# A change to a kernel

A Trainium2 kernel in raw Bass. Each change is traced through the code before it is run; then its result is given, and at the end why.

## The inputs

From the reference program:

~~~python
kernel_name = 'mk_conv_seq_d2_conv_nchw256_r2_a24d8c'
~~~

The reference program's inputs, by name, type and shape:

~~~text
x: float32 [8, 128, 32, 32]
L0_conv_theta_w: float32 [128, 128]
L0_conv_theta_b: float32 [128]
L0_conv_phi_w: float32 [128, 128]
L0_conv_phi_b: float32 [128]
L0_conv_g_w: float32 [128, 128]
L0_conv_g_b: float32 [128]
L0_conv_wz_w: float32 [128, 128]
L0_conv_wz_b: float32 [128]
L0_conv_w: float32 []
L1_conv_Wq: float32 [16, 128]
L1_conv_bq: float32 [16]
L1_conv_Wk: float32 [16, 128]
L1_conv_bk: float32 [16]
L1_conv_Wv: float32 [128, 128]
L1_conv_bv: float32 [128]
L1_conv_gamma: float32 []
L1_conv_Wf: float32 [128, 256]
L1_conv_bf: float32 [128]
~~~

## The kernel

This version passes the check below. Parts that the changes do not touch are left out, as marked.

~~~python
from contextlib import ExitStack
import concourse.bass as bass
from concourse import mybir
B, C, N, CK = 8, 128, 1024, 16
P = 128
HALF = N // 2
TPB = HALF // P
KT = N // P
CPB = 4
ROW = 32
BLOCKS = []
for _i in range(B + 2):
    if _i < B:
        BLOCKS.append((0, _i, 0))
    _between = [(1, _i - 2, 1)] if 0 <= _i - 2 else []
    _second = [(0, _i, 1)] if _i < B else []
    BLOCKS += _second + _between if _i == B - 1 else _between + _second
    if 0 <= _i - 1 < B:
        BLOCKS.append((1, _i - 1, 0))
# ... lines 20 to 26 stand in the diff
    at = {k: ([], []) for k in range(LAST_STEP)}
    def put(k, when, *groups):
        at[k][when].extend(groups)
    for n in range(4):
        put(n, 1, ("g", 0, n))
    put(5, 0, ("theta", 1, 0))
    put(5, 1, ("theta", 1, 1))
# ... lines 34 to 88 left out
    put(t + 13, 0, ("f", B - 2, 1))
    put(t + 13, 1, ("v", B - 2, 3))
    put(t + 14, 1, ("y", B - 1, 1))
# ... lines 92 to 122 stand in the diff
SPLIT_X = {3: 1, 14: 2, **{LOOP_FROM + PERIOD * (i - 2) + 9: i + 1 for i in range(2, B - 1)}}
FETCH_X = {0: 0, 2: 1, **{LOOP_FROM + PERIOD * (i - 2) + 4: i for i in range(2, B)}}
KEEP_X = {1: 0, 5: 1, **{LOOP_FROM + PERIOD * (i - 2) + 8: i for i in range(2, B)}}
# ... lines 126 to 128 left out
W_K = W_Q + CK
W_COLS = 7 * P + 2 * CK
SPLIT_COLS = 5 * P
def build(nc, x, x_tiles, weights_t, columns, qk_bias, g_bias, gates, out, turned):
    f32, f32r = mybir.dt.float32, mybir.dt.float32r
    ALU, ACT, AX = mybir.AluOpType, mybir.ActivationFunctionType, mybir.AxisListType
    with ExitStack() as ctx:
        def sb(name, shape, dt=f32):
            return ctx.enter_context(nc.sbuf_tensor(name, shape, dt))
        def sem(name):
            return ctx.enter_context(nc.semaphore(name))
# ... lines 140 to 150 left out
        qk_b = sb("qk_b", [P, 3])
        gate = sb("gate", [P, 2])
        keep = sb("keep", [P, 2])
        ident = sb("ident", [P, P])
        ones = sb("ones", [P, P])
        ones_r = sb("ones_r", [P, P], f32r)
        warm = sb("warm", [P, 1])
        x_raw = sb("x_raw", [P, N])
        x_hi = sb("x_hi", [P, N], f32r)
        x_lo = sb("x_lo", [P, N], f32r)
        x_keep_0 = sb("x_keep_0", [P, N])
        x_keep = sb("x_keep", [P, N])
        theta_hi = sb("theta_hi", [P, N], f32r)
        theta_lo = sb("theta_lo", [P, N], f32r)
        phi_hi = sb("phi_hi", [P, N], f32r)
        phi_lo = sb("phi_lo", [P, N], f32r)
        proj_full = sb("proj_full", [P, 2, HALF])
        values_full = sb("values_full", [P, N])
        g_hi = sb("g_hi", [P, N], f32r)
        g_lo = sb("g_lo", [P, N], f32r)
        v_hi = sb("v_hi", [P, N], f32r)
        v_lo = sb("v_lo", [P, N], f32r)
        qk_op = [sb("qk_op_0", [P, N], f32r), sb("qk_op_1", [P, N], f32r)]
        k_op = [sb("k_op_0", [P, N], f32r), sb("k_op_1", [P, N], f32r)]
        qk_low = sb("qk_low", [P, HALF], f32r)
        fulls = sb("fulls", [P, FULLS, N])
        pt_hi = sb("pt_hi", [P, 2, KT, HALF], f32r)
        pt_lo = sb("pt_lo", [P, 2, KT, HALF], f32r)
        neg_max = sb("neg_max", [P, 16])
        log_sum = sb("log_sum", [P, 2, TPB])
        shift = sb("shift", [P, 2, TPB])
# ... lines 182 to 187 stand in the diff
        y_lo = sb("y_lo", [P, HALF], f32r)
        z_full = sb("z_full", [P, HALF])
        z_hi = sb("z_hi", [P, N], f32r)
        z_lo = sb("z_lo", [P, N], f32r)
        f_part = sb("f_part", [P, N])
# ... lines 193 to 208 stand in the diff
            return x_raw if b == B - 1 else x_keep_0 if b % 2 else f_part
        scores = ctx.enter_context(nc.psum_tensor("scores", [P, 2, N], f32))
        trans = ctx.enter_context(nc.psum_tensor("trans", [P, N], f32))
        accum = ctx.enter_context(nc.psum_tensor("accum", [P, HALF], f32))
        misc = ctx.enter_context(nc.psum_tensor("misc", [P, HALF], f32))
# ... lines 214 to 225 left out
        x_split = sem("x_split")
        x_fetched = sem("x_fetched")
        x_kept = sem("x_kept")
        scores_ready = sem("scores_ready")
        max_ready = sem("max_ready")
        probs_ready = sem("probs_ready")
        trans_ready = sem("trans_ready")
        pt_hi_ready = sem("pt_hi_ready")
        pt_lo_ready = sem("pt_lo_ready")
        pv_done = sem("pv_done")
        accum_drained = sem("accum_drained")
        r_inv_ready = sem("r_inv_ready")
        misc_ready = sem("misc_ready")
        misc_drained = sem("misc_drained")
        qk_hi_ready = sem("qk_hi_ready")
        k_cleared = sem("k_cleared")
        k_copied = [sem("k_copied_0"), sem("k_copied_1")]
        proj_split = sem("proj_split")
        first_ready = sem("first_ready")
# ... lines 245 to 257 stand in the diff
        shift_in = [sem("shift_in_0"), sem("shift_in_1")]
        late_scores_ready = sem("late_scores_ready")
        late_ready = sem("late_ready")
        late_hi_ready = sem("late_hi_ready")
        late_lo_ready = sem("late_lo_ready")
        stored = [sem("stored_0"), sem("stored_1")]
# ... lines 264 to 286 stand in the diff
            return each * (2 * b + h + 1)
        def projection(kind, b, h):
            return 8 * b + 4 * (kind == "phi") + 2 * h + 2
        def cols(h):
            return slice(h * HALF, (h + 1) * HALF)
        def f(ap):
            return ap.bitcast(f32)
        def steps(engine, emit):
            for k in range(LAST_STEP):
                emit(k)
        def full_of(fill):
# ... lines 298 to 312 stand in the diff
        def quarter_free(engine, kind, b, h):
            if kind == "g" and b == 1:
                engine.wait_ge(g_split, halves(0, h, 2))
            elif kind == "g" and b > 1:
                engine.wait_ge(v_split, halves(b - 2, h, 2))
            elif kind == "v" and b < B - 1:
                engine.wait_ge(g_split, halves(b + 1, h, 2))
            elif kind == "v":
                engine.wait_ge(v_split, halves(b - 1, h, 2))
        def value_quarter(quarter):
            full = values_full[:, :].rearrange("p (q n c) -> p q n c", q=4, n=2)
            main, cross = (misc[:, :].rearrange("p (n s c) -> p n s c", n=2, s=2)[:, :, s, :] for s in (0, 1))
# ... lines 325 to 331 stand in the diff
            for h in range(2):
                sp.dma_start(x_raw[:, cols(h)], x_tiles[0, :, cols(h)]).then_inc(x_first[h], 16)
            sp.dma_start(col[:, :], columns).then_inc(small_loaded, 16)
            sp.dma_start(qk_b[:, :], qk_bias).then_inc(small_loaded, 16)
            sp.dma_start(gate[:, :], gates.partition_broadcast(P)).then_inc(small_loaded, 16)
            sp.dma_start(g_bias_rows[:, :], g_bias.partition_broadcast(P)).then_inc(small_loaded, 16)
            sp.dma_start(w_all[:, 2 * P:W_COLS], weights_t[:, 2 * P:W_COLS]).then_inc(rest_loaded, 16)
            def emit(k):
# ... lines 340 to 343 left out
                if k in FETCH_X:
                    b = FETCH_X[k]
                    if b == 1:
                        sp.wait_ge(x_fetched, 16)
                    if b >= 2:
                        sp.wait_ge(misc_drained, groups(("z", b - 1, 1)))
                    dst = x_keep_0 if b == 0 else x_keep
# ... lines 351 to 358 stand in the diff
                    _, b, h = BLOCKS[gb]
                    rows = turned[b, h]
                    for pair in range(2):
                        if k == TPB * gb + 3 + 2 * pair:
                            sp.wait_ge(shift_split, 3 * pairs(gb, pair))
                            sp.dma_start(rows[pair].rearrange("r t p -> p (r t)"), shift_parts[:, h, pair, :, :].rearrange("p r t -> p (r t)"),
                                         allow_slow_non_contiguous=True).then_inc(shift_out[pair], 16)
# ... lines 366 to 381 stand in the diff
                nc.tensor.matmul(dst, hi_l, hi_r, start=True, stop=False)
                nc.tensor.matmul(dst, hi_l, lo_r, start=False, stop=False)
                return nc.tensor.matmul(dst, lo_l, hi_r, start=False, stop=True)
            def unit_scores(k):
                layer, b, h = BLOCKS[k // TPB]
                t = k % TPB
                if k >= 2:
                    pe.wait_ge(probs_ready, units(k - 2))
                if t == 0 and layer == 0:
# ... lines 391 to 397 stand in the diff
                    if t == 0 and layer == 0 and half == 1:
                        pe.wait_ge(proj_split, projection("phi", b, 1))
                    dst = scores[:, k % 2, cols(half)]
                    if layer == 0:
                        queries = slice((TPB * h + t) * P, (TPB * h + t + 1) * P)
                        (t_hi, t_lo), (p_hi, p_lo) = theta_of(b), phi_of(b)
# ... lines 404 to 423 stand in the diff
                    last.then_inc(trans_ready, 1)
            def late_scores(gb, j):
                _, b, h = BLOCKS[gb]
                pe.wait_ge(shift_in[h], 16 * (b + 1))
# ... lines 428 to 453 stand in the diff
                if ORDER[group]:
                    pe.wait_ge(misc_drained, ORDER[group])
                if kind in ("theta", "phi"):
                    w0 = W_THETA if kind == "theta" else W_PHI
                    pe.wait_ge(x_split, 2 * (b + 1))
                    last = three(misc[:, :], w_hi[:, w0:w0 + P], w_lo[:, w0:w0 + P], x_hi[:, cols(h)], x_lo[:, cols(h)])
                elif kind in ("g", "v"):
# ... lines 461 to 468 left out
                    for n in range(2):
# ... lines 470 to 472 left out
                        last = nc.tensor.matmul(misc[:, c0:c0 + P], m_lo[:, tile], w[:, 0, :], start=False, stop=True)
                elif kind == "y":
                    pe.wait_ge(accum_drained, drained(block_index(0, b, h)))
                    for n in range(4):
                        last = nc.tensor.transpose(misc[:, n * P:(n + 1) * P], ut[:, h, n * P:(n + 1) * P], ident[:, :])
                elif kind == "z":
                    pe.wait_ge(y_split, halves(b, h, 2))
                    last = three(misc[:, :], w_hi[:, W_Z:W_Z + P], w_lo[:, W_Z:W_Z + P], y_hi[:, :], y_lo[:, :])
                elif kind == "qk":
                    if (b, h) == (0, 0):
                        pe.wait_ge(wqk_split, 2)
                    pe.wait_ge(z_split, halves(b, h, 2))
                    last = three(misc[:, :], wqk_hi[:, :], wqk_lo[:, :], z_hi[:, cols(h)], z_lo[:, cols(h)])
# ... lines 486 to 491 stand in the diff
                    last = nc.tensor.matmul(misc[:, P:P + 1], w_all[:, W_F1:W_F1 + P], col[:, 3:4],
                                            start=True, stop=True)
                last.then_inc(misc_ready, 1)
            pe.wait_ge(consts_ready, 2)
            for _ in range(WARM_UP):
                nc.tensor.matmul(misc[:, :], ones_r[:, :], ones_r[:, :].unsqueeze(1).broadcast_to([P, 4, P]),
# ... lines 498 to 504 left out
            def emit(k):
# ... lines 506 to 510 left out
                before, after = SCHEDULE[k]
                for group in before:
                    small(group)
                for gb in range(len(BLOCKS)):
                    for c in range(CPB):
                        if VALUE_STEPS[gb][c] == k:
                            value_chunk(gb, c)
                for group in after:
# ... lines 519 to 525 stand in the diff
        def _(act):
            act.dma_start(w_all[:, 0:2 * P], weights_t[:, 0:2 * P]).then_inc(weights_loaded, 16)
            act.wait_ge(consts_ready, 1)
            nc.scalar.preload_act_table_set("natural_log_exp_and_others")
            nc.scalar.activation(warm[:, :], ones[:, 0:1], ACT.Exp)
            for h in range(2):
                act.wait_ge(x_first[h], 16)
                nc.scalar.activation(x_hi[:, cols(h)], x_raw[:, cols(h)], ACT.Copy).then_inc(x_first_hi, 1)
            act.wait_ge(small_loaded, 64)
            for n, (h, i) in enumerate(((0, 0), (0, 1), (1, 0), (1, 1))):
                act.wait_ge(first_ready, n + 1)
                hi, _ = theta_of(0) if i == 0 else phi_of(0)
                nc.scalar.activation(hi[:, cols(h)], scores[:, i, cols(h)], ACT.Identity,
                                     bias=col[:, i:i + 1]).then_inc(first_hi, 1)
# ... lines 540 to 553 stand in the diff
            def pair_log(gb, pair):
                at = slice(2 * pair, 2 * pair + 2)
                act.wait_ge(probs_ready, units(TPB * gb + 2 * pair + 1))
                if pairs(gb, pair) > 4:
                    act.wait_ge(shift_split, 3 * (pairs(gb, pair) - 4))
                nc.scalar.activation(log_sum[:, BLOCKS[gb][2], at], row_sum[:, slot(gb), at], ACT.Ln).then_inc(log_ready, 1)
            def unit_hi(k):
                gb, t = divmod(k, TPB)
                for bank in range(2):
                    act.wait_ge(trans_ready, banks(k, bank))
                    if t == 0 and bank == 0:
                        side_free(act, gb)
                    nc.scalar.activation(pt_hi[:, side(gb), 4 * bank:4 * bank + 4, t * P:(t + 1) * P],
                                         trans[:, cols(bank)].rearrange("p (n q) -> p n q", n=4),
                                         ACT.Copy).then_inc(pt_hi_ready, 1)
            def late_exp(gb, j):
                act.wait_ge(late_scores_ready, late(gb, j))
                full_free(act, ("late", gb, j))
# ... lines 572 to 578 stand in the diff
                    quarter, main, _ = value_quarter(h)
                    if h % 2 == 0:
                        quarter_free(act, kind, b, h // 2)
                    nc.scalar.activation(quarter, main, ACT.Copy).then_inc(v_copied, 1)
                    return
                if kind in ("theta", "phi"):
                    c = 0 if kind == "theta" else 1
                    if projection(kind, b, h) > 4:
                        act.wait_ge(proj_split, projection(kind, b, h) - 4)
                    nc.scalar.activation(proj_full[:, h, :], misc[:, :], ACT.Identity,
                                         bias=col[:, c:c + 1]).then_inc(misc_drained, 1)
# ... lines 590 to 602 stand in the diff
                nc.scalar.activation(dst[:, :], dst[:, :], ACT.Identity, scale=keep[:, 0:1],
                                     bias=keep[:, 1:2]).then_inc(x_kept, 1)
            def emit(k):
                gb = drained_block(k)
                if gb is not None and BLOCKS[gb][0] == 0:
                    _, b, h = BLOCKS[gb]
                    act.wait_ge(pv_done, chunks(gb, CPB - 1))
                    if b > 0:
                        act.wait_ge(misc_ready, groups(("y", b - 1, h)))
# ... lines 612 to 618 stand in the diff
                    gb, t = divmod(k - 1, TPB)
                    if gb in LATE and t % 2:
# ... lines 621 to 629 left out
        def _(dve):
# ... lines 631 to 638 left out
            for h in range(2):
                dve.wait_ge(x_first_hi, h + 1)
                nc.vector.tensor_tensor(x_lo[:, cols(h)], x_raw[:, cols(h)], f(x_hi[:, cols(h)]),
                                        ALU.subtract).then_inc(x_split, 1)
            dve.wait_ge(small_loaded, 64)
            for n, (h, i) in enumerate(((0, 0), (0, 1), (1, 0), (1, 1))):
                dve.wait_ge(first_hi, n + 1)
# ... lines 646 to 655 stand in the diff
                for column in (0, 2):
                    nc.vector.tensor_scalar(qk_b[0:4 * CK, column:column + 1], qk_b[0:4 * CK, column:column + 1], CK ** -0.5,
                                            None, ALU.mult).then_inc(consts_ready, 1)
                dve.wait_ge(wqk_made, 1)
                for side, w0, scale in ((0, W_Q, CK ** -0.5), (1, W_K, 1.0)):
                    for n in range(3):
                        nc.vector.tensor_scalar(wqk[:, side, n, :], w_all[:, w0:w0 + CK], scale, None,
# ... lines 663 to 670 stand in the diff
            def unit_max(k):
                dve.wait_ge(scores_ready, units(k))
                if k >= 16:
                    gb = k // TPB - 4
                    if gb in LATE:
                        dve.wait_ge(shift_split, 3 * pairs(gb, 1))
                    dve.wait_ge(probs_ready, units(k - 16))
                nc.vector.tensor_reduce(neg_max[:, k % 16:k % 16 + 1], scores[:, k % 2, :], AX.X, ALU.max,
                                        negate=True).then_inc(max_ready, 1)
            def unit_lo(k):
                gb, t = divmod(k, TPB)
                for bank in range(2):
                    dve.wait_ge(pt_hi_ready, banks(k, bank))
                    if t == 0 and bank == 0:
                        side_free(dve, gb)
                    at = (slice(None), side(gb), slice(4 * bank, 4 * bank + 4), slice(t * P, (t + 1) * P))
                    nc.vector.tensor_tensor(pt_lo[at], trans[:, cols(bank)].rearrange("p (n q) -> p n q", n=4),
# ... lines 688 to 705 stand in the diff
                four = misc[:, :].rearrange("p (n c) -> p n c", n=4)
                if kind in ("g", "v"):
# ... lines 708 to 732 left out
                else:
                    nc.vector.scalar_tensor_tensor(f_bias[:, :], misc[:, P:P + 1], gate[:, 1:2], col[:, 4:5],
                                                   ALU.mult, ALU.add).then_inc(setup_done, 1)
                    nc.vector.tensor_scalar(wv[:, :], misc[:, 0:P], gate[:, 1:2], None,
                                            ALU.mult).then_inc(misc_drained, 1)
                    dve.wait_ge(misc_drained, groups(group))
                    nc.vector.tensor_copy(wv_parts[:, 0, :], wv[:, :]).then_inc(wv_split, 1)
                    dve.wait_ge(wv_split, 1)
                    nc.vector.tensor_tensor(wv_parts[:, 1, :], wv[:, :], f(wv_parts[:, 0, :]), ALU.subtract).then_inc(wv_split, 1)
            def emit(k):
# ... lines 743 to 775 stand in the diff
        @block.gpsimd
        def _(pool):
            nc.gpsimd.memset(ident[:, :], 0.0).then_inc(ident_ready, 1)
            def round_to(hi, full):
                return nc.gpsimd.tensor_copy(hi, full)
# ... lines 781 to 819 left out
            def split_v(b, h):
                pool.wait_ge(misc_drained, groups(("v", b, 2 * h + 1)))
                if b > 0:
                    last = (0, 0, 1) if b == 1 else (0, b, 1) if b == B - 1 else (1, b - 2, 1)
                    pool.wait_ge(pv_done, chunks(block_index(*last), CPB - 1))
                hi, lo = v_of(b)
                parts(values_full[:, cols(h)], hi[:, cols(h)], lo[:, cols(h)], v_split, halves(b, h, 2))
            def split_shift(gb, pair):
                at, n = slice(2 * pair, 2 * pair + 2), 3 * pairs(gb, pair)
# ... lines 829 to 832 left out
                hi, lo = shift_parts[:, BLOCKS[gb][2], pair, 0, :], shift_parts[:, BLOCKS[gb][2], pair, 1, :]
                nc.gpsimd.tensor_tensor(shift[:, BLOCKS[gb][2], at], neg_max[:, k:k + 2], log_sum[:, BLOCKS[gb][2], at],
                                        ALU.subtract).then_inc(shift_split, 1)
                pool.wait_ge(shift_split, n - 2)
                nc.gpsimd.tensor_copy(hi.bitcast(f32r), shift[:, BLOCKS[gb][2], at]).then_inc(shift_split, 1)
                pool.wait_ge(shift_split, n - 1)
# ... lines 839 to 848 stand in the diff
                for gb in LATE:
                    for pair in range(2):
                        if k == TPB * gb + 3 + 2 * pair:
# ... lines 852 to 859 stand in the diff
            nc.gpsimd.affine_select(out=ident[:, :], in_=ident[:, :], compare_op=ALU.not_equal, fill=1.0, base=0,
                                    pattern=[[-1, P]], channel_multiplier=1).then_inc(ident_ready, 1)
            rest = slice(2 * P, SPLIT_COLS)
            pool.wait_ge(rest_loaded, 16)
            nc.gpsimd.tensor_copy(w_hi[:, rest], w_all[:, rest]).then_inc(rest_split, 1)
# ... lines 865 to 879 left out
    qk = np.zeros((P, 3), np.float32)
    for side, bias, low in ((0, a(L1_conv_bq), 1), (4 * CK, a(L1_conv_bk), 2)):
# ... lines 882 to 902 left out
    turned = nc.dram_tensor("turned", (B, 2, 2, 2, 2, P), mybir.dt.float32, kind="Internal").ap()
# ... lines 904 to 906 left out
~~~

## The check

Each version is built for the chip and then run in the instruction-level simulator with its race detector on. The run must end, and the outputs must be finite and agree with the reference within bounds. A version can fail by a data race, a semaphore race, a deadlock, NaN or inf, wrong values, a read of memory that it has not written, or a refusal by the build. The simulator fills memory that was never written with NaN and refuses most reads of bytes that still belong to an earlier tile.

## Change 1, to the kernel above

~~~diff
--- before.py
+++ after.py
@@ -20,7 +20,7 @@
 UNITS = TPB * len(BLOCKS)
 PERIOD = 16
 LOOP_FROM = 20
-LAST_STEP = UNITS + 11
+LAST_STEP = UNITS + 5
 def block_index(layer, b, h):
     return BLOCKS.index((layer, b, h))
 def _schedule():
@@ -92,31 +92,37 @@
     put(t + 15, 1, ("qk", B - 1, 0))
     put(t + 17, 0, ("z", B - 1, 1))
     put(t + 17, 1, ("f", B - 1, 0))
+    put(t + 17, 1, ("r", B - 3, 1))
     put(t + 18, 1, ("qk", B - 1, 1))
+    put(t + 19, 1, ("r", B - 2, 0))
     for n in range(4):
         put(t + 20 + n, 1, ("v", B - 1, n))
+    put(t + 24, 1, ("r", B - 2, 1))
     put(t + 25, 1, ("f", B - 1, 1))
+    put(t + 27, 1, ("r", B - 1, 0))
+    put(t + 30, 1, ("r", B - 1, 1))
     return at
 SCHEDULE = _schedule()
 ORDER = {}
 for _k in range(LAST_STEP):
     for _g in SCHEDULE[_k][0] + SCHEDULE[_k][1]:
         ORDER[_g] = len(ORDER)
-LATE_STEPS = {gb: tuple(TPB * gb + 9 + j for j in range(CPB)) for gb in range(len(BLOCKS)) if BLOCKS[gb][0] == 1}
-LATE_STEPS.update({24: (109, 110, 111, 112), 27: (116, 117, 118, 119), 28: (120, 121, 122, 123),
-                   29: (124, 125, 126, 127), 30: (128, 129, 130, 131), 31: (132, 133, 134, 135)})
-VALUE_STEPS = [tuple(TPB * gb + (14 if BLOCKS[gb][0] else 6) + c for c in range(CPB)) for gb in range(len(BLOCKS))]
-VALUE_STEPS[0], VALUE_STEPS[1] = (6, 6, 7, 7), (10, 10, 11, 11)
-VALUE_STEPS[24], VALUE_STEPS[27], VALUE_STEPS[28] = (114, 115, 116, 117), (118, 119, 120, 121), (122, 123, 124, 125)
-VALUE_STEPS[29], VALUE_STEPS[30], VALUE_STEPS[31] = (126, 127, 128, 129), (130, 131, 132, 133), (134, 135, 136, 137)
+LATE = [gb for gb in range(len(BLOCKS)) if BLOCKS[gb][0] == 1 and gb <= 24]
+TURNED = [gb for gb in range(len(BLOCKS)) if gb not in LATE]
+LATE_STEPS = {gb: tuple(TPB * gb + 9 + j for j in range(CPB)) for gb in LATE}
+LATE_STEPS[24] = (110, 111, 112, 113)
+HURRIED = {0: (6, 6, 7, 7), 1: (10, 10, 11, 11), 24: (114, 114, 115, 115), 27: (116, 116, 117, 117), 30: (126, 126, 127, 127), 31: (128, 128, 130, 131)}
+VALUE_STEPS = [HURRIED.get(gb, tuple(TPB * gb + (14 if gb in LATE else 6) + c for c in range(CPB))) for gb in range(len(BLOCKS))]
+ASIDE = 24
 VALUE_ORDER = sorted(range(len(BLOCKS)), key=lambda gb: VALUE_STEPS[gb])
-FIRST = [gb for gb in range(len(BLOCKS)) if BLOCKS[gb][0] == 0]
-LATE = [gb for gb in range(len(BLOCKS)) if BLOCKS[gb][0] == 1]
+SIDES = [gb for gb in VALUE_ORDER if gb != ASIDE]
+R_STEPS = {TPB * gb + 6: gb for gb in TURNED if BLOCKS[gb][0] == 1 and gb != 27}
+R_STEPS[116] = 27
 FILLS = []
 for _k in range(LAST_STEP):
     FILLS += [("late", gb, j) for gb in LATE for j in range(CPB) if LATE_STEPS[gb][j] == _k]
-    if 0 <= _k - 1 < UNITS and (_k - 1) // TPB in FIRST:
-        FILLS.append(("first", _k - 1))
+    if 0 <= _k - 1 < UNITS and (_k - 1) // TPB in TURNED:
+        FILLS.append(("turned", _k - 1))
 FULLS = 3
 SPLIT_V = {k: (b, n // 2) for k in range(LAST_STEP) for kind, b, n in SCHEDULE[k][0] + SCHEDULE[k][1]
            if kind == "v" and n % 2 == 1}
@@ -182,6 +188,8 @@
         shift_parts = sb("shift_parts", [P, 2, 2, 2, 2])
         row_sum = sb("row_sum", [P, 4, TPB])
         r_inv = sb("r_inv", [P, 4, TPB])
+        r_hi = sb("r_hi", [P, TPB], f32r)
+        r_lo = sb("r_lo", [P, TPB])
         ut = sb("ut", [P, 2, HALF])
         y_full = sb("y_full", [P, HALF])
         y_hi = sb("y_hi", [P, HALF], f32r)
@@ -193,16 +201,13 @@
         o_sb = sb("o_sb", [P, N])
         g_hi_0 = sb("g_hi_0", [P, N], f32r)
         g_lo_0 = sb("g_lo_0", [P, N], f32r)
+        diag_hi, diag_lo, r_rows = x_hi[:, 0:HALF], x_lo[:, 0:HALF], proj_full[:, 0, :]
         def theta_of(b):
             return (v_hi, v_lo) if b == 0 else (theta_hi, theta_lo)
         def phi_of(b):
             return (z_hi, z_lo) if b == 0 else (phi_hi, phi_lo)
         def g_of(b):
             return (g_hi_0, g_lo_0) if b == 0 else (g_hi, g_lo)
-        def qk_of(b):
-            return theta_hi if b == B - 1 else qk_op[b % 2]
-        def k_of(b):
-            return phi_hi if b == B - 1 else k_op[b % 2]
         def v_of(b):
             return (g_hi, g_lo) if b == B - 1 else (g_hi_0, g_lo_0) if b % 2 else (v_hi, v_lo)
         def f_of(b):
@@ -245,13 +250,17 @@
         first_hi = sem("first_hi")
         x_first = [sem("x_first_0"), sem("x_first_1")]
         x_first_hi = sem("x_first_hi")
+        r_split = sem("r_split")
         keep_made = sem("keep_made")
+        diag_ready = sem("diag_ready")
         g_biased = sem("g_biased")
         v_copied = sem("v_copied")
         g_split = sem("g_split")
         v_split = sem("v_split")
         y_split = sem("y_split")
         z_split = sem("z_split")
+        last_scaled = sem("last_scaled")
+        out_ready = sem("out_ready")
         log_ready = sem("log_ready")
         shift_split = sem("shift_split")
         shift_out = [sem("shift_out_0"), sem("shift_out_1")]
@@ -264,23 +273,38 @@
         def units(k):
             return k + 1
         def banks(k, bank):
-            return 2 * (TPB * FIRST.index(k // TPB) + k % TPB) + bank + 1
+            return 2 * (TPB * TURNED.index(k // TPB) + k % TPB) + bank + 1
         def late(gb, j):
             return CPB * LATE.index(gb) + j + 1
         def pairs(gb, pair):
             return 2 * LATE.index(gb) + pair + 1
         def sums(gb):
-            return FIRST.index(gb) + 1
+            return TURNED.index(gb) + 1
+        def turned_second(gb):
+            return sum(1 for n in TURNED if BLOCKS[n][0] == 1 and n <= gb)
         def drained(gb):
             return VALUE_ORDER.index(gb) + 1
         def chunks(gb, c):
             return CPB * VALUE_ORDER.index(gb) + c + 1
         def side(gb):
-            return VALUE_ORDER.index(gb) % 2
+            return SIDES.index(gb) % 2
         def side_free(engine, gb):
-            n = VALUE_ORDER.index(gb)
+            n = SIDES.index(gb)
             if n >= 2:
-                engine.wait_ge(pv_done, CPB * (n - 1))
+                engine.wait_ge(pv_done, chunks(SIDES[n - 2], CPB - 1))
+        def pair_tiles(gb, j):
+            if gb == ASIDE:
+                tiles = ((theta_hi, theta_lo), (phi_hi, phi_lo), (x_hi, x_lo), (g_hi, g_lo))[j]
+                return tuple(tile[:, :] for tile in tiles)
+            return tuple(pt[:, side(gb), 2 * j:2 * j + 2, :].rearrange("p n q -> p (n q)") for pt in (pt_hi, pt_lo))
+        def pair_free(engine, gb, j):
+            if gb == ASIDE and j < 2:
+                engine.wait_ge(scores_ready, units(TPB * block_index(0, B - 1, 1) + TPB - 1))
+            elif gb == ASIDE:
+                engine.wait_ge(*((misc_ready, groups(("g", B - 1, 3))) if j == 2 else
+                                 (pv_done, chunks(block_index(0, B - 1, 1), CPB - 1))))
+            elif j == 0:
+                side_free(engine, gb)
         def groups(group):
             return ORDER[group] + 1
         def halves(b, h, each=1):
@@ -298,15 +322,19 @@
             return FILLS.index(fill) % FULLS
         def full_free(engine, fill):
             n = FILLS.index(fill) - FULLS
-            if n >= 0 and FILLS[n][0] == "first":
+            if n >= 0 and FILLS[n][0] == "turned":
                 engine.wait_ge(trans_ready, banks(FILLS[n][1], 1))
             elif n >= 0:
                 engine.wait_ge(late_lo_ready, late(*FILLS[n][1:]))
         def late_fills(k):
-            return [(gb, j) for kind, gb, *rest in FILLS if kind == "late" for j in rest if LATE_STEPS[gb][j] == k]
+            return [(gb, j) for gb in LATE for j in range(CPB) if LATE_STEPS[gb][j] == k]
         def slot(gb):
             layer, _, h = BLOCKS[gb]
             return 2 * layer + h
+        def last_result(pair):
+            return scores[:, 0, pair * HALF:pair * HALF + 2 * P]
+        def last_cols(pair):
+            return slice(HALF + pair * 2 * P, HALF + (pair + 1) * 2 * P)
         def drained_block(k):
             ended = [gb for gb in range(len(BLOCKS)) if VALUE_STEPS[gb][-1] == k - 1]
             return ended[0] if ended else None
@@ -325,7 +353,7 @@
             return full[:, quarter, :, :], main, cross
         def summed_block(k):
             gb, off = divmod(k - 5, TPB)
-            return gb if off == 0 and gb in FIRST else None
+            return gb if off == 0 and gb in TURNED else None
         block = ctx.enter_context(nc.Block())
         @block.sync
         def _(sp):
@@ -351,8 +379,9 @@
                     sp.dma_start(dst[:, :], x[b]).then_inc(x_fetched, 16)
                 for kind, b, h in SCHEDULE[k][0] + SCHEDULE[k][1]:
                     if kind == "qk":
-                        both, keys = qk_of(b), k_of(b)
-                        sp.wait_ge(k_cleared, 6 if b == B - 1 else 4)
+                        both, keys = qk_op[b % 2], k_op[b % 2]
+                        if b == 0 or b == 1:
+                            sp.wait_ge(k_cleared, 4)
                         sp.wait_ge(misc_drained, groups((kind, b, h)))
                         sp.dma_start(f(keys[0:3 * CK, cols(h)]), f(both[4 * CK:7 * CK, cols(h)])).then_inc(k_copied[h], 16)
                 for gb in LATE:
@@ -366,16 +395,25 @@
                     if k == TPB * gb + 7:
                         for pair in range(2):
                             sp.wait_ge(shift_out[pair], 16 * (LATE.index(gb) + 1))
-                        sp.dma_start(f(qk_of(b)[3 * CK:3 * CK + 2, cols(h)]).rearrange("r (q c) -> r q c", q=2),
+                        sp.dma_start(f(qk_op[b % 2][3 * CK:3 * CK + 2, cols(h)]).rearrange("r (q c) -> r q c", q=2),
                                      rows.rearrange("q r t p -> r q (t p)")).then_inc(shift_in[h], 16)
                 gb = drained_block(k)
-                if gb is not None and BLOCKS[gb][0] == 1:
+                if gb in LATE:
                     _, b, h = BLOCKS[gb]
                     sp.wait_ge(accum_drained, drained(gb))
                     sp.dma_start(out[b, :, cols(h)], o_sb[:, cols(h)]).then_inc(stored[h], 16)
+                elif gb is not None and BLOCKS[gb][0] == 1:
+                    _, b, h = BLOCKS[gb]
+                    sp.wait_ge(out_ready, turned_second(gb))
+                    if gb < len(BLOCKS) - 1:
+                        sp.dma_start(out[b, :, cols(h)], o_sb[:, cols(h)]).then_inc(stored[h], 16)
+                    else:
+                        sp.dma_start(out[b, :, last_cols(0)], o_sb[:, last_cols(0)]).then_inc(stored[h], 16)
+                        sp.wait_ge(out_ready, turned_second(gb) + 1)
+                        sp.dma_start(out[b, :, last_cols(1)], o_sb[:, last_cols(1)]).then_inc(stored[h], 16)
             steps(sp, emit)
             sp.wait_ge(stored[0], 16 * B)
-            sp.wait_ge(stored[1], 16 * B)
+            sp.wait_ge(stored[1], 16 * (B + 1))
         @block.tensor
         def _(pe):
             def three(dst, hi_l, lo_l, hi_r, lo_r):
@@ -391,7 +429,7 @@
                     pe.wait_ge(proj_split, projection("phi", b, 0))
                 if t == 0 and layer == 1:
                     pe.wait_ge(misc_drained, groups(("qk", b, 1)))
-                    pe.wait_ge(k_cleared, 6 if b == B - 1 else 4)
+                    pe.wait_ge(k_cleared, 4)
                     for half in range(2):
                         pe.wait_ge(k_copied[half], 16 * (b + 1))
                 for half in range(2):
@@ -404,20 +442,20 @@
                         last = three(dst, t_hi[:, queries], t_lo[:, queries], p_hi[:, cols(half)], p_lo[:, cols(half)])
                     else:
                         q0 = h * HALF + t * P
-                        last = nc.tensor.matmul(dst, qk_of(b)[:, q0:q0 + P], k_of(b)[:, cols(half)],
+                        last = nc.tensor.matmul(dst, qk_op[b % 2][:, q0:q0 + P], k_op[b % 2][:, cols(half)],
                                                 start=True, stop=True)
                 last.then_inc(scores_ready, 1)
             def trans_free(fill, bank):
                 n = FILLS.index(fill) - 1
-                if n >= 0 and FILLS[n][0] == "first":
+                if n >= 0 and FILLS[n][0] == "turned":
                     pe.wait_ge(pt_lo_ready, banks(FILLS[n][1], bank))
                 elif n >= 0 and bank == 0:
                     pe.wait_ge(late_ready, late(*FILLS[n][1:]))
             def unit_transposes(k):
                 pe.wait_ge(probs_ready, units(k))
-                full = full_of(("first", k))
+                full = full_of(("turned", k))
                 for bank in range(2):
-                    trans_free(("first", k), bank)
+                    trans_free(("turned", k), bank)
                     for n in range(4 * bank, 4 * bank + 4):
                         last = nc.tensor.transpose(trans[:, n * P:(n + 1) * P], fulls[:, full, n * P:(n + 1) * P],
                                                    ident[:, :])
@@ -428,26 +466,36 @@
                 for bank in range(2):
                     trans_free(("late", gb, j), bank)
                     tile = slice((2 * j + bank) * P, (2 * j + bank + 1) * P)
-                    last = nc.tensor.matmul(trans[:, cols(bank)], k_of(b)[:, tile], qk_of(b)[:, cols(h)],
+                    last = nc.tensor.matmul(trans[:, cols(bank)], k_op[b % 2][:, tile], qk_op[b % 2][:, cols(h)],
                                             start=True, stop=True)
                 last.then_inc(late_scores_ready, 1)
             def value_chunk(gb, c):
                 layer, b, h = BLOCKS[gb]
                 hi, lo = g_of(b) if layer == 0 else v_of(b)
-                if layer == 1:
+                last_block = gb == len(BLOCKS) - 1
+                if gb in LATE:
                     pe.wait_ge(late_lo_ready, late(gb, c))
                 if c == 0:
-                    if layer == 0:
+                    if gb in TURNED and not last_block:
                         pe.wait_ge(pt_lo_ready, banks(TPB * gb + TPB - 1, 1))
                     pe.wait_ge(g_split if layer == 0 else v_split, halves(b, 1, 2))
-                    if drained(gb) > 1:
+                    if drained(gb) > 1 and not last_block:
                         pe.wait_ge(accum_drained, drained(gb) - 1)
-                for n in range(2 * c, 2 * c + 2):
+                tiles, queries = range(2 * c, 2 * c + 2), slice(0, HALF)
+                if last_block:
+                    pair, part = divmod(c, 2)
+                    pe.wait_ge(pt_lo_ready, banks(TPB * gb + 2 * pair + 1, part))
+                    tiles, queries = range(4 * part, 4 * part + 4), slice(pair * 2 * P, (pair + 1) * 2 * P)
+                dst = last_result(pair) if last_block else accum[:, :]
+                for n in tiles:
                     tile = slice(n * P, (n + 1) * P)
-                    p_hi, p_lo = pt_hi[:, side(gb), n, :], pt_lo[:, side(gb), n, :]
-                    nc.tensor.matmul(accum[:, :], hi[:, tile], p_hi, start=(n == 0), stop=False)
-                    nc.tensor.matmul(accum[:, :], hi[:, tile], p_lo, start=False, stop=False)
-                    last = nc.tensor.matmul(accum[:, :], lo[:, tile], p_hi, start=False, stop=(n == KT - 1))
+                    if gb == ASIDE:
+                        p_hi, p_lo = (part[:, cols(n % 2)] for part in pair_tiles(gb, n // 2))
+                    else:
+                        p_hi, p_lo = pt_hi[:, side(gb), n, queries], pt_lo[:, side(gb), n, queries]
+                    nc.tensor.matmul(dst, hi[:, tile], p_hi, start=(n == 0), stop=False)
+                    nc.tensor.matmul(dst, hi[:, tile], p_lo, start=False, stop=False)
+                    last = nc.tensor.matmul(dst, lo[:, tile], p_hi, start=False, stop=(n == KT - 1))
                 last.then_inc(pv_done, 1)
             def small(group):
                 kind, b, h = group
@@ -486,6 +534,10 @@
                 elif kind == "f":
                     last = three(misc[:, :], w_hi[:, W_F2:W_F2 + P], w_lo[:, W_F2:W_F2 + P],
                                  z_hi[:, cols(h)], z_lo[:, cols(h)])
+                elif kind == "r":
+                    pe.wait_ge(diag_ready, 2 * turned_second(block_index(1, b, h)))
+                    nc.tensor.matmul(misc[:, :], ones_r[:, :], diag_hi, start=True, stop=False)
+                    last = nc.tensor.matmul(misc[:, :], ones_r[:, :], diag_lo, start=False, stop=True)
                 else:
                     pe.wait_ge(consts_ready, 4)
                     nc.tensor.matmul(misc[:, 0:P], w_all[:, W_V:W_V + P], w_all[:, W_F1:W_F1 + P], start=True, stop=True)
@@ -519,7 +571,7 @@
                     small(group)
                 for gb, j in late_fills(k):
                     late_scores(gb, j)
-                if 0 <= k - 1 < UNITS and (k - 1) // TPB in FIRST:
+                if 0 <= k - 1 < UNITS and (k - 1) // TPB in TURNED:
                     unit_transposes(k - 1)
             steps(pe, emit)
         @block.scalar
@@ -540,14 +592,16 @@
             def unit_exp(k):
                 gb, t = divmod(k, TPB)
                 act.wait_ge(max_ready, units(k))
-                if gb in FIRST:
-                    full_free(act, ("first", k))
-                    if t == 0 and sums(gb) > 2:
-                        act.wait_ge(r_inv_ready, sums(gb) - 2)
-                    result = fulls[:, full_of(("first", k)), :]
+                if t == 0:
+                    before = [n for n in range(gb) if slot(n) == slot(gb)]
+                    if before and before[-1] in TURNED:
+                        act.wait_ge(r_inv_ready, sums(before[-1]))
+                    elif before:
+                        act.wait_ge(log_ready, pairs(before[-1], 1))
+                if gb in TURNED:
+                    full_free(act, ("turned", k))
+                    result = fulls[:, full_of(("turned", k)), :]
                 else:
-                    if t == 0 and pairs(gb, 0) > 4:
-                        act.wait_ge(log_ready, pairs(gb, 0) - 3)
                     result = scores[:, k % 2, :]
                 nc.scalar.activation(result, scores[:, k % 2, :], ACT.Exp, bias=neg_max[:, k % 16:k % 16 + 1],
                                      accum_out=row_sum[:, slot(gb), t:t + 1]).then_inc(probs_ready, 1)
@@ -572,7 +626,7 @@
                 nc.scalar.activation(fulls[:, full_of(("late", gb, j)), :], trans[:, :], ACT.Exp).then_inc(late_ready, 1)
             def small(group):
                 kind, b, h = group
-                if kind not in ("theta", "phi", "v", "qk", "f"):
+                if kind not in ("theta", "phi", "v", "qk", "f", "r"):
                     return
                 act.wait_ge(misc_ready, groups(group))
                 if kind == "v":
@@ -590,13 +644,17 @@
                 elif kind == "qk":
                     nc.scalar.activation(qk_low[:, :], misc[:, :], ACT.Identity, scale=qk_b[:, 1:2],
                                          bias=qk_b[:, 2:3]).then_inc(qk_hi_ready, 1)
-                else:
+                elif kind == "f":
                     if b > 1 and b != B - 1:
                         act.wait_ge(accum_drained, drained(block_index(1, b - 2, h)))
                     if (b, h) == (0, 0):
                         act.wait_ge(setup_done, 1)
                     nc.scalar.activation(f_of(b)[:, cols(h)], misc[:, :], ACT.Identity,
                                          bias=f_bias[:, :]).then_inc(misc_drained, 1)
+                else:
+                    if (b, h) == (5, 1):
+                        act.wait_ge(proj_split, projection("phi", B - 1, 1))
+                    nc.scalar.activation(r_rows, misc[:, :], ACT.Copy).then_inc(misc_drained, 1)
             def keep_x(b):
                 act.wait_ge(x_fetched, 16 * (b + 1))
                 dst = x_keep_0 if b == 0 else x_keep
@@ -612,7 +670,7 @@
                     nc.scalar.activation(ut[:, h, :], accum[:, :], ACT.Copy).then_inc(accum_drained, 1)
                 for gb, j in late_fills(k - 1):
                     late_exp(gb, j)
-                if 0 <= k - 2 < UNITS and (k - 2) // TPB in FIRST:
+                if 0 <= k - 2 < UNITS and (k - 2) // TPB in TURNED:
                     unit_hi(k - 2)
                 if 0 <= k - 1 < UNITS:
                     unit_exp(k - 1)
@@ -646,10 +704,6 @@
                 hi, lo = theta_of(0) if i == 0 else phi_of(0)
                 nc.vector.scalar_tensor_tensor(lo[:, cols(h)], scores[:, i, cols(h)], col[:, i:i + 1], f(hi[:, cols(h)]),
                                                ALU.add, ALU.subtract).then_inc(proj_split, 2)
-            def clear_keys(keys, n):
-                nc.vector.memset(keys[:, :].bitcast(f32), 0.0).then_inc(k_cleared, 1)
-                dve.wait_ge(k_cleared, 2 * n + 1)
-                nc.vector.memset(keys[2 * CK:4 * CK, :].bitcast(f32), 1.0).then_inc(k_cleared, 1)
             def late_setup():
                 dve.wait_ge(rest_loaded, 16)
                 dve.wait_ge(consts_ready, 2)
@@ -663,8 +717,10 @@
                                                 ALU.mult).then_inc(wqk_made, 1)
                 dve.wait_ge(wqk_made, 7)
                 flat = wqk[:, :, :, :].rearrange("p s n c -> p (s n c)")
-                for n in range(2):
-                    clear_keys(k_op[n], n)
+                for n, keys in enumerate(k_op):
+                    nc.vector.memset(keys[:, :].bitcast(f32), 0.0).then_inc(k_cleared, 1)
+                    dve.wait_ge(k_cleared, 2 * n + 1)
+                    nc.vector.memset(keys[2 * CK:4 * CK, :].bitcast(f32), 1.0).then_inc(k_cleared, 1)
                 nc.vector.tensor_copy(wqk_hi[:, :], flat).then_inc(wqk_split, 1)
                 dve.wait_ge(wqk_split, 1)
                 nc.vector.tensor_tensor(wqk_lo[:, :], flat, f(wqk_hi[:, :]), ALU.subtract).then_inc(wqk_split, 1)
@@ -688,18 +744,16 @@
                                             f(pt_hi[at]), ALU.subtract).then_inc(pt_lo_ready, 1)
             def late_lo(gb, j):
                 dve.wait_ge(late_hi_ready, late(gb, j))
-                if j == 0:
-                    side_free(dve, gb)
-                at = (slice(None), side(gb), slice(2 * j, 2 * j + 2), slice(0, HALF))
-                nc.vector.tensor_tensor(pt_lo[at], fulls[:, full_of(("late", gb, j)), :].rearrange("p (n q) -> p n q", n=2),
-                                        f(pt_hi[at]), ALU.subtract).then_inc(late_lo_ready, 1)
+                pair_free(dve, gb, j)
+                hi, lo = pair_tiles(gb, j)
+                nc.vector.tensor_tensor(lo, fulls[:, full_of(("late", gb, j)), :], f(hi), ALU.subtract).then_inc(late_lo_ready, 1)
             def small(group):
                 kind, b, h = group
-                if kind in ("theta", "phi", "f"):
+                if kind in ("theta", "phi", "f", "r"):
                     return
                 if kind == "qk":
                     dve.wait_ge(qk_hi_ready, halves(b, h))
-                    nc.vector.scalar_tensor_tensor(qk_of(b)[:, cols(h)], misc[:, :], qk_b[:, 0:1], f(qk_low[:, :]),
+                    nc.vector.scalar_tensor_tensor(qk_op[b % 2][:, cols(h)], misc[:, :], qk_b[:, 0:1], f(qk_low[:, :]),
                                                    ALU.add, ALU.subtract).then_inc(misc_drained, 1)
                     return
                 dve.wait_ge(misc_ready, groups(group))
@@ -743,33 +797,49 @@
                 gb = drained_block(k)
                 if gb is not None and BLOCKS[gb][0] == 1:
                     _, b, h = BLOCKS[gb]
-                    dve.wait_ge(pv_done, chunks(gb, CPB - 1))
-                    dve.wait_ge(misc_drained, groups(("f", b, h)))
+                    if gb in TURNED:
+                        dve.wait_ge(misc_drained, groups(("r", b, h)))
                     if b > 0:
                         dve.wait_ge(stored[h], 16 * b)
-                    nc.vector.tensor_tensor(o_sb[:, cols(h)], accum[:, :], f_of(b)[:, cols(h)],
-                                            ALU.add).then_inc(accum_drained, 1)
+                    if gb in LATE:
+                        dve.wait_ge(pv_done, chunks(gb, CPB - 1))
+                        dve.wait_ge(misc_drained, groups(("f", b, h)))
+                        nc.vector.tensor_tensor(o_sb[:, cols(h)], accum[:, :], f_of(b)[:, cols(h)],
+                                                ALU.add).then_inc(accum_drained, 1)
+                    elif gb < len(BLOCKS) - 1:
+                        dve.wait_ge(pv_done, chunks(gb, CPB - 1))
+                        nc.vector.tensor_tensor(o_sb[:, cols(h)], accum[:, :], r_rows,
+                                                ALU.mult).then_inc(accum_drained, 1)
+                    else:
+                        dve.wait_ge(misc_drained, groups(("f", b, h)))
+                        for pair in range(2):
+                            dve.wait_ge(pv_done, chunks(gb, 2 * pair + 1))
+                            at = last_cols(pair)
+                            nc.vector.tensor_tensor(o_sb[:, at], last_result(pair), r_rows[:, at.start - HALF:at.stop - HALF],
+                                                    ALU.mult).then_inc(last_scaled, 1)
+                            dve.wait_ge(last_scaled, pair + 1)
+                            nc.vector.tensor_tensor(o_sb[:, at], o_sb[:, at], f_of(b)[:, at],
+                                                    ALU.add).then_inc(out_ready, 1)
                 gb = summed_block(k)
                 if gb is not None:
                     dve.wait_ge(probs_ready, units(TPB * gb + TPB - 1))
-                    if sums(gb) > 2:
-                        _, b, h = BLOCKS[gb]
+                    layer, b, h = BLOCKS[gb]
+                    if layer == 0 and b > 0:
                         dve.wait_ge(misc_drained, groups(("y", b - 1, h)))
+                    elif layer == 1 and (b, h) >= (6, 1):
+                        dve.wait_ge(r_split, 2 * turned_second(block_index(1, b - 1, h)))
                     nc.vector.reciprocal(r_inv[:, slot(gb), :], row_sum[:, slot(gb), :]).then_inc(r_inv_ready, 1)
-                if 0 <= k - 2 < UNITS and (k - 2) // TPB in FIRST:
+                for gb, j in late_fills(k - 2):
+                    late_lo(gb, j)
+                if 0 <= k - 2 < UNITS and (k - 2) // TPB in TURNED:
                     unit_lo(k - 2)
-                if k == 2:
+                if k == 6:
                     late_setup()
-                if k == TPB * FIRST[-1] + TPB + 2:
-                    dve.wait_ge(scores_ready, units(TPB * FIRST[-1] + TPB - 1))
-                    clear_keys(k_of(B - 1), 2)
                 before, after = SCHEDULE[k]
                 for group in before:
                     small(group)
                 if 0 <= k < UNITS:
                     unit_max(k)
-                for gb, j in late_fills(k - 1):
-                    late_lo(gb, j)
                 for group in after:
                     small(group)
             steps(dve, emit)
@@ -839,10 +909,9 @@
                 nc.gpsimd.tensor_tensor(lo.bitcast(f32r), shift[:, BLOCKS[gb][2], at], hi, ALU.subtract).then_inc(shift_split, 1)
             def late_hi(gb, j):
                 pool.wait_ge(late_ready, late(gb, j))
-                if j == 0:
-                    side_free(pool, gb)
-                nc.gpsimd.tensor_copy(pt_hi[:, side(gb), 2 * j:2 * j + 2, :].rearrange("p n q -> p (n q)"),
-                                      fulls[:, full_of(("late", gb, j)), :]).then_inc(late_hi_ready, 1)
+                pair_free(pool, gb, j)
+                hi, _ = pair_tiles(gb, j)
+                nc.gpsimd.tensor_copy(hi, fulls[:, full_of(("late", gb, j)), :]).then_inc(late_hi_ready, 1)
             def emit(k):
                 if k in SPLIT_X:
                     split_x(SPLIT_X[k])
@@ -852,8 +921,32 @@
                             split_shift(gb, pair)
                 for gb, j in late_fills(k - 1):
                     late_hi(gb, j)
+                gb = R_STEPS.get(k)
+                if gb is not None and BLOCKS[gb][0] == 1:
+                    _, b, h = BLOCKS[gb]
+                    n = turned_second(gb)
+                    pool.wait_ge(r_inv_ready, sums(gb))
+                    if n > 1:
+                        pool.wait_ge(misc_ready, groups(("r", b, 0) if h else ("r", b - 1, 1)))
+                    else:
+                        pool.wait_ge(pv_done, chunks(ASIDE, 2))
+                    round_to(r_hi[:, :], r_inv[:, slot(gb), :]).then_inc(r_split, 1)
+                    pool.wait_ge(r_split, 2 * n - 1)
+                    nc.gpsimd.tensor_tensor(r_lo[:, :], r_inv[:, slot(gb), :], f(r_hi[:, :]), ALU.subtract).then_inc(r_split, 1)
+                    pool.wait_ge(r_split, 2 * n)
+                    eye = ident[:, :].unsqueeze(1).broadcast_to([P, TPB, P])
+                    for diag, r in ((diag_hi, f(r_hi[:, :])), (diag_lo, r_lo[:, :])):
+                        nc.gpsimd.tensor_tensor(diag.rearrange("p (n q) -> p n q", n=TPB), eye,
+                                                r.unsqueeze(2).broadcast_to([P, TPB, P]), ALU.mult).then_inc(diag_ready, 1)
                 for group in SCHEDULE[k][0] + SCHEDULE[k][1]:
                     small(group)
+                gb = drained_block(k)
+                if gb in TURNED and BLOCKS[gb][0] == 1 and gb < len(BLOCKS) - 1:
+                    _, b, h = BLOCKS[gb]
+                    pool.wait_ge(accum_drained, drained(gb))
+                    pool.wait_ge(misc_drained, groups(("f", b, h)))
+                    nc.gpsimd.tensor_tensor(o_sb[:, cols(h)], o_sb[:, cols(h)], f_of(b)[:, cols(h)],
+                                            ALU.add).then_inc(out_ready, 1)
                 if k in SPLIT_V:
                     split_v(*SPLIT_V[k])
             pool.wait_ge(ident_ready, 1)
~~~

### Trace

1. The diff, in order.
 - Schedule: LAST_STEP goes from 139 to 133; five "r" groups join the `misc` order; LATE becomes layer-1 blocks up to 24, and TURNED is the rest; LATE_STEPS, VALUE_STEPS, ASIDE, SIDES, R_STEPS and FILLS are redone.
 - Buffers: `r_hi` and `r_lo` are new; `diag_*` alias `x_hi`/`x_lo`, and `r_rows` aliases `proj_full`. b = 7 uses `qk_op[1]`/`k_op[1]`.
 - Semaphores: `r_split`, `diag_ready`, `last_scaled`, `out_ready`.
 - Helpers: `side_free`, `pair_tiles`, `pair_free`, `full_free`, `last_result`.
 - SP: stores wait on `out_ready`, and the last store is split in two.
 - PE: value chunks for blocks 24 and 31, and "r" matmuls.
 - ACT: `row_sum` waits, and "r" copies.
 - DVE: `late_setup` moves from step 2 to step 6; `late_lo` moves from `late_fills(k - 1)` after `unit_max` to `late_fills(k - 2)` before `unit_lo`; outputs are scaled.
 - Pool: diagonals and the final add.

2. Blocks by hand. 0,1 = (0,0,·); 4 = (1,0,0); 21 = (0,6,0), 22 = (1,4,1), 23 = (0,6,1), 24 = (1,5,0), 25 and 26 = (0,7,·), 27 = (1,5,1), 28 and 29 = (1,6,·), 30 and 31 = (1,7,·). UNITS is 128. LATE is 4,6,…,24, eleven blocks, so `late(24,2)` is 4·10+3 = 43.

3. Value of t. PE's `y(7,1)` at t+14 waits for block 26, whose chunks run at 110 to 113 and which ACT drains at step 114, so t is at least 99. DVE at step 118 waits `misc_drained, groups(("r", b, h))` for r(5,1), at PE step t+17. PE's block 28 chunk 0 at step 118 waits for that DVE step. With t = 101 the matmul would follow that chunk on PE and never run. So t is 99 or 100, and 100 matches LOOP_FROM + 5·PERIOD.

4. Does the last block overwrite live scores? Chunk 0 of block 31, at step 128, writes `scores[:, 0, 0:256]`. Unit 126 used slot 0. PE's transposes at step 127 wait `probs_ready, units(k)` for unit 126, and its exp waited for its max. The two pairs start at columns 0 and 512, so they sit in different 2 KiB banks, as the Trainium skill's PSUM page sizes them. Closed.

5. Is `r_rows` overwritten while DVE reads it? For r(6,0), r(6,1) and r(7,0), PE waited `accum_drained` of the previous block at steps 118, 122 and 126. Block 31 skips that wait, but pool waits `accum_drained, drained(30)` at step 128 before it makes the diagonals for r(7,1) at step 130. Closed by `diag_ready`.

6. Does `split_v(7,·)` destroy `g_hi` under block 24's chunk 3? Its printed wait names only block 26. It runs at steps 121 and 123, and pool at step 118 already waited `accum_drained` of block 27, behind DVE's `pv_done` wait, which is later in VALUE_ORDER than block 24. Closed. The `x_hi` alias waits `pv_done, chunks(ASIDE, 2)`, which covers chunk 2.

7. Is `qk_op[1]` rewritten early for b = 7? qk(7,0) is at step 115. The last b = 5 readers are late scores at 110 to 113 and unit scores at 108 to 111, earlier in PE's order. Matmuls complete in program order by the Trainium skill's TensorE page. Closed.

8. `out_ready`: pool increments 1 to 4, DVE 5 and 6. DVE's two follow r(7,1), which follows pool's step-130 diagonals, issued after pool's fourth increment. `stored[1]` reaches 16·9, matching SP's new wait.

9. The `late_lo` move and the three-slot ring. Normally one fill is listed per step (late 41–44, turned 45–48). Block 24 overlaps turned blocks. FILLS from step 109, with a = turned 108:
 - step 110: a+1 = late 0, a+2 = turned 109
 - step 111: a+3 = late 1, a+4 = turned 110
 - step 112: a+5 = late 2, a+6 = turned 111
 - step 113: a+7 = late 3, a+8 = turned 112

 `full_free` looks back `FULLS` = 3, so turned 112 looks at a+5, late 2, and executes `engine.wait_ge(late_lo_ready, late(*FILLS[n][1:]))`, that is, 43.

10. Who waits, and who supplies? `unit_exp(112)` is at ACT step 113 (`unit_exp(k - 1)`). `late_lo(24, 2)` has LATE_STEP 112, and the new `for gb, j in late_fills(k - 2)` puts it at DVE step 114. So ACT step 113 cannot pass `unit_exp` until DVE finishes step 113 and enters 114.

11. Can DVE finish step 113 by itself? It holds `put(t + 13, 1, ("v", B - 2, 3))`, and DVE's `small` executes `dve.wait_ge(misc_ready, groups(group))` for a "v" group. PE issues v(6,3) only after `pe.wait_ge(misc_drained, ORDER[group])`. The preceding order includes `put(t + 13, 0, ("f", B - 2, 1))`, f(6,1), in the "before" list of the same step. f is drained by ACT alone: `nc.scalar.activation(f_of(b)[:, cols(h)], misc[:, :], …).then_inc(misc_drained, 1)`.

12. Could ACT drain f(6,1) before its `unit_exp(112)`? ACT's `emit` is printed from its first line through `unit_exp`: drained block, `late_exp`, `unit_hi`, `unit_exp`, with no line missing in the numbering. The `small` calls can only be in the omitted lines after that. So f(6,1) follows the blocked exp on ACT's in-order stream.

13. The cycle: ACT `unit_exp(112)` waits for DVE `late_lo(24,2)` at 114; DVE at 113 waits for PE's v(6,3); PE waits for ACT's f(6,1) drain; that drain is behind `unit_exp(112)`. In the previous position, step 113 ahead of the "after" groups, `late_lo(24,2)` would have stood ahead of DVE's wait for v(6,3). Nothing else increments `late_lo_ready`.

14. Other deadlock suspicion: `late_setup` at step 6 supplies `consts_ready` 4 to PE's setup group. That group's step is left out, so no verdict rests on it. The accesses checked in steps 4 to 8 closed.

15. Forecast: the cycle at step 113 holds on every schedule, since it is made only of in-order streams and semaphore counts. It comes before any output of blocks 27 to 31. The run stops with ACT, DVE and PE waiting on each other.

Verdict before the run: it deadlocks (chance of passing: 4 in 100).

### Result

The version deadlocked.

~~~text
DeadlockException: Deadlock detected!
simulate(): machine quiescent with 8 timeline(s) still parked — deadlock:
  Core 0: DVE waits for ACT, ACT waits for DVE.
  Core 0: DVE is stuck at I-6353 (TensorTensor, kernel.py:771): v_copied (Sem140) is 24 and must be >= 25. ACT I-4952 (Activation, kernel.py:636) would add 1, but comes 2 instructions after I-4949, where ACT is stuck; 7 more instructions would add to it.
  Core 0: ACT is stuck at I-4949 (Activation, kernel.py:606): late_lo_ready (Sem156) is 40 and must be >= 41. DVE I-6362 (TensorTensor, kernel.py:749) would add 1, but comes 6 instructions after I-6353, where DVE is stuck; 3 more instructions would add to it.
  Core 0: PL is stuck at I-7259 (EventSemaphore, just before kernel.py:850): misc_drained (Sem125) is 141 and must be >= 143. ACT I-4981 (Activation, kernel.py:652) would add 1, but comes 19 instructions after I-4949, where ACT is stuck; 20 more instructions would add to it.
  Core 0: PE is stuck at I-3313 (EventSemaphore, just before kernel.py:520): misc_drained (Sem125) is 141 and must be >= 142. ACT I-4981 (Activation, kernel.py:652) would add 1, but comes 19 instructions after I-4949, where ACT is stuck; 20 more instructions would add to it.
  Core 0: SP is stuck at I-218 (DMACopy, kernel.py:386): misc_drained (Sem125) is 141 and must be >= 149. ACT I-4981 (Activation, kernel.py:652) would add 1, but comes 19 instructions after I-4949, where ACT is stuck; 20 more instructions would add to it.
~~~

## Trying a fix

Steps 9, 10 and 13 found this cycle two units late. `late_lo_ready` 41 is `late(24, 0)`, awaited by `unit_exp(110)`; DVE's `v_copied` 25 is v(6,0), copied behind that exp. `late_lo` at `late_fills(k - 2)` comes too late; it must precede both SCHEDULE groups at `k - 1`.

~~~diff
--- before.py
+++ after.py
@@ -830,5 +830,5 @@
                         dve.wait_ge(r_split, 2 * turned_second(block_index(1, b - 1, h)))
                     nc.vector.reciprocal(r_inv[:, slot(gb), :], row_sum[:, slot(gb), :]).then_inc(r_inv_ready, 1)
-                for gb, j in late_fills(k - 2):
+                for gb, j in late_fills(k - 1):
                     late_lo(gb, j)
                 if 0 <= k - 2 < UNITS and (k - 2) // TPB in TURNED:
~~~

Each `late_lo(24, j)` now needs only PE's late scores, ACT's `late_exp` and Pool's `late_hi`, all ahead of the blocked exp, and runs before DVE's v groups. `side_free` names chunks of the previous step, so waiting earlier within the step should add no cycle. Left-out small and Pool lines could still hold one. Blocks 27 to 31 have not run yet, so an aliasing race or another deadlock could be hidden there; this keeps the chance below certainty. Chance of passing: 80 in 100.

The patched version passed the check.

The passing run bears out the repair; the patched version was not run on a chip. It cures the fault: `late_lo` is issued one DVE step earlier, still before `unit_lo`. It gives up the `k - 2` step. Retiming `LATE_STEPS[24]` is an untested alternative. "must precede both SCHEDULE groups" guesses at v(6,0)'s left-out step. "needs only" omits `pair_free`, which block 24 uses in place of `side_free`. "Blocks 27 to 31 have not run yet": units 108 and 109 had.

## Why change 1 failed

The deciding rule comes from code and message: a wait whose only increment lies behind it never ends. The Trainium skill calls the ScalarE and VectorE queues strict FIFO, so a chip would hang too (not run). Before the change block 27 was late, so its units took no `fulls` slot, and no `unit_exp` of that block looked back to a late fill of block 24.

The trace in hindsight. Steps 9 and 10 decided it: the three-slot look-back and `late_lo` at `late_fills(k - 2)`. The mechanism is right, the instance is not. Step 13, "ACT `unit_exp(112)` waits for DVE `late_lo(24,2)`", is false: ACT stops earlier, so 43 is never tested. Its "DVE at 113 waits for PE's v(6,3)" is false too: DVE stops at v(6,0), on ACT's copy. Step 15, "the cycle at step 113 holds on every schedule", is false: ACT is parked at step 111, and the direct link is `v_copied`, not PE and f(6,1). PE is only parked behind it, so step 15's "ACT, DVE and PE waiting on each other" is false too: the message names only ACT and DVE in the cycle. Step 12 used the left-out tail of ACT's `emit`, by numbering. Step 14's doubt about `late_setup` is settled: DVE got past it at step 6. The patched version passed with the ring's order unchanged, so the mixed order is harmless once `late_lo` comes early enough. It put `late_lo` ahead of both groups, so step 13's remark on the previous position stays untested.

To carry over. When fills of two kinds start to alternate in a ring, list the merged order and test every look-back against the in-order position of its releasing instruction, starting with the first mixed fill, especially where that instruction moved later in the same change.
